# A change to a kernel

A Trainium2 kernel in raw Bass. Each change is traced through the code before it is run; then its result is given, and at the end why.

## The inputs

From the reference program:

~~~python
kernel_name = 'mk_adaln_d1_jaxref_r8_f4a0f6'
~~~

The reference program's inputs, by name, type and shape:

~~~text
L0_attn_x: float32 [2, 1024, 256]
L0_attn_Wq: float32 [256, 2048]
L0_attn_bq: float32 [2048]
L0_attn_Wk: float32 [256, 2048]
L0_attn_bk: float32 [2048]
L0_attn_Wv: float32 [256, 2048]
L0_attn_bv: float32 [2048]
L0_attn_Wo: float32 [2048, 256]
L0_attn_bo: float32 [256]
L0_ffn_wq_gate: int32 [704, 256]
L0_ffn_s_gate: float32 [704]
L0_ffn_wq_up: int32 [704, 256]
L0_ffn_s_up: float32 [704]
L0_ffn_wq_down: int32 [256, 704]
L0_ffn_s_down: float32 [256]
L0_c: float32 [2, 256]
L0_wmod: float32 [256, 1536]
~~~

## The kernel

This version passes the check below. Parts that the changes do not touch are left out, as marked.

~~~python
from contextlib import ExitStack
import numpy as np
import concourse.bass as bass
from concourse import mybir
F32 = mybir.dt.float32
F32R = mybir.dt.float32r
BF16 = mybir.dt.bfloat16
I32 = mybir.dt.int32
ALU = mybir.AluOpType
ACT = mybir.ActivationFunctionType
AX = mybir.AxisListType.X
P = 128
# ... lines 13 to 17 left out
KT = DIM // P
NQ = SEQ // P
NTT = TOK // P
CH = 512
NCH = TOK // CH
HM = (HID + P - 1) // P
HLAST = HID - (HM - 1) * P
FULL = HM - 1
PAIRS = HEADS // 2
UNITS = 2 * BATCH
TILES = UNITS * NQ
SQUARE = 32
EPS = 1e-5
SCALE = DH ** -0.5
WHOLE = 256.0
ZERO_POINT = 128.0
MASKED = -3.0e38
COL_BQ, COL_BK, COL_BV = 0, HEADS, 2 * HEADS
COL_C = 3 * HEADS
COL_SG = COL_C + BATCH * KT
COL_SU = COL_SG + HM
COL_SD = COL_SU + HM
NCOLS = COL_SD + KT
SROWS = NCOLS - COL_SG
MOD_SA, MOD_CA, MOD_SB, MOD_CB, MOD_GA, MOD_GB = (KT * j for j in range(6))
LATE_PAIRS = [(which, p) for p in range(HM // 2) for which in range(2)]
DOWN_PAIRS = HM // 2
GU = 8
GU_F32 = 4
NORMAL_AT = {6: 2}
EARLY_NORMAL_AT = {9: 3}
TURN_AT = {7: (4,), 8: (5,), 13: (6,), 14: (7,)}
LOW_AT = {0: (2,), 1: (3,), 8: (4, 5), 14: (6,), 15: (7,)}
PAUSE_AT = {1: 1}
OUT_TILES = [(2 * n, 2) for n in range(NTT // 2 - 2)] + [(n, 1) for n in range(NTT - 4, NTT)]
ORDER = [0, 7, 1, 6, 2, 5, 3, 4]
P_AT = [0, 1, 9, 11, 0, 3, 9, 13]
P_BLOCKS = 18
ALL_UNITS = PAIRS * UNITS
SIDE = (7, 6, 5)
SIDE_STEPS = [s for s in range(NQ) if ORDER[s] in SIDE]
# ... lines 59 to 65 stand in the diff
    here = T_GROUPS if u != ALL_UNITS - 1 else [(t + 4) // 4 for t in ORDER]
# ... lines 67 to 112 stand in the diff
    TENSOR_PLAN: """turn:6.0- turn:7.0- turn:7.1- make:P0- make:P1- xn2:0 xn2:1 make:W00- make:W01- make:W10- make:W11-
        xn2:2 xn2:3 ffn:0 ffn:1 ffn:2 ffn:3 ffn:4 ffn:5""",
    SCALAR_PLAN: """exp:7- turn:6.0- turn:7.0- turn:7.1- silu_table:0 high:P0- normal:0 normal:1 normal:2 normal:3
        normal:4 normal:5 normal:6 normal:7 high:P1- h2out:0 h2out:1 h2out:2 silu:0 h2out:3 silu:1 gu:0 silu:2 gu:1 silu:3 gu:2
# ... lines 117 to 125 stand in the diff
    plan = last.get(u, {}).get(plan, plan)
    for token in plan.split():
        what, name = token.rstrip("+-").split(":")
        v = u + {"+": 1, "-": -1}.get(token[-1], 0)
        if what == "split":
            which = "QKVO".index(name)
            n = v // UNITS + (which != WO)
            if v % UNITS == (0 if which == WO else 2) and n < PAIRS and v < ALL_UNITS:
                out.append((what, which, n))
        elif name[0] in "LDXB":
            kind = {"L": "late", "D": "down", "X": "width", "B": "bias"}[name[0]]
            out.append((what, v, (kind, int(name[1:] or 0))))
        elif what in ("float", "largest", "moments", "newton", "normal", "ffn", "silu", "gu", "xn", "xout", "xlow",
                      "gates", "bias", "gated", "xn2", "h2out", "silu_table", "mods"):
            out.append((what, v, (int(name),)))
        elif name[0] in "KQ":
            if 1 <= v < ALL_UNITS:
                out.append((what, v, ("qk", v, int(name[0] == "K"), int(name[1]))))
# ... lines 144 to 151 stand in the diff
                out.append((what, v, piece))
        elif v == -1 and name[0] == "P":
            out.append((what, v, ("v", 0, 2 + int(name[1]))))
        elif 0 <= v < ALL_UNITS:
            if name[0] == "P":
                out.append((what, v, ("pv", v, int(name[1]))))
            elif name[0] == "W":
                out.append((what, v, ("wo", v, int(name[1]), int(name[2]))))
            else:
                out.append((what, v, tuple(int(x) for x in name.split("."))))
    return out
FIRST_QK = [("qk", 0, 1, 0), ("qk", 0, 0, 0), ("qk", 0, 1, 1), ("qk", 0, 0, 1)]
FIRST_V = [("v", 0, 0), ("v", 0, 1)]
BEFORE_LOOP = FIRST_QK + FIRST_V + [piece for what, _, piece in unit_plan(TENSOR_PLAN, 0) if what == "make"]
PIECES = FIRST_QK + FIRST_V + [piece for u in range(ALL_UNITS + 1) for what, _, piece in unit_plan(TENSOR_PLAN, u)
                               if what == "make"]
PIECE_AT = {piece: n for n, piece in enumerate(PIECES)}
RANK = {piece: sum(other[0] == piece[0] for other in PIECES[:n]) for piece, n in PIECE_AT.items()}
PER_PASS = {"qk": 4 * UNITS, "v": 2 * UNITS, "pv": 2 * UNITS, "wo": 4 * UNITS, "gate": 0, "bias": 0, "late": 0, "down": 0, "width": 0}
PIECES_PER_PASS = sum(PER_PASS.values())
class Span:
    def __init__(self, first, last, i=None):
        self.i = i
        self.units = range(first, last) if i is None else range(first + UNITS, last + UNITS)
    def work(self, plan):
        return [x for u in self.units for x in unit_plan(plan, u)]
    def count(self, n, per_round):
        return n if self.i is None else self.i * per_round + (n - per_round)
    def pieces(self, piece):
        return self.count(PIECE_AT[piece] + 1, PIECES_PER_PASS)
    def rank(self, piece, more=0):
        return self.count(RANK[piece] + more, PER_PASS[piece[0]])
    def bank(self, piece):
        return PIECE_AT[piece] % 2
    def before(self, piece):
        n = PIECE_AT[piece]
        return PIECES[n - 2] if n >= 2 else None
    def tiles(self, u, step):
        return self.count(u * NQ + step, TILES)
    def passes(self, n):
        return self.count(n, 1)
    def groups(self, u, step, more=0):
        return self.count(u * T_UNIT + first_group(u, step) + more, UNITS * T_UNIT)
    def swaps(self, piece, earlier=0):
        return self.count((RANK[piece] - 4 - earlier) // 2 * 32 + 32, PER_PASS["qk"] // 2 * 32)
    def cosines(self, piece):
        return self.count(RANK[piece] - 3, PER_PASS["qk"])
    def sides(self, u, step, more=0):
        return self.count(u * N_SIDE + sum(s < step for s in SIDE_STEPS) + more, UNITS * N_SIDE)
    def units_done(self, u, each=1):
        return self.count((u + 1) * each, UNITS * each)
def unit_batch(u):
    return u // 2 % BATCH
def build(nc, x, wq, bq, wk, bk, wv, bv, wo, bo, wq_gate, s_gate, wq_up, s_up, wq_down, s_down, c, wmod,
          cos, sin, out):
    with ExitStack() as ctx:
        def sem(name):
            return ctx.enter_context(nc.semaphore(name))
        base = (nc.sbuf_base + 31) // 32 * 32
        KB = 1024
        A_HTH, A_HTL, A_Y = 0, 16 * KB, 32 * KB
        A_QK, A_V, A_PT = 48 * KB, 80 * KB, 112 * KB
        A_W, A_ROPE, A_RAW, A_P, A_SMALL = 148 * KB, 172 * KB, 188 * KB, 194 * KB, 194 * KB + 512 * P_BLOCKS
        A_WO, A_O = A_W + 12 * KB, A_W + 16 * KB
        A_SIDE = nc.sbuf_usable_end // 32 * 32 - base - 14 * KB - 512
        small_at = [A_SMALL]
        def at(name, offset, shape, dt):
            return nc.alloc_sbuf_tensor_at(name, shape, dt, offset=base + offset)
        def small(name, shape, dt):
            size = int(np.prod(shape[1:])) * (2 if dt == BF16 else 4)
            t = at(name, small_at[0], shape, dt)
            small_at[0] += (size + 31) // 32 * 32
            return t
        hT_hi = at("hT_hi", A_HTH, [P, KT, TOK], F32R)
        hT_lo = at("hT_lo", A_HTL, [P, KT, TOK], F32R)
        y = at("y", A_Y, [P, NTT, DIM], F32)
        qk_hi = at("qk_hi", A_QK, [P, 2, 2, SEQ], F32R)
        qk_lo = at("qk_lo", A_QK + 16 * KB, [P, 2, 2, SEQ], F32R)
        qk_cos = at("qk_cos", A_QK + 16 * KB, [P, 2, 2, SEQ], F32)
        v_hi = at("v_hi", A_V, [P, BATCH, NQ, 2 * DH], F32R)
        v_lo = at("v_lo", A_V + 16 * KB, [P, BATCH, NQ, 2 * DH], F32R)
        pT_hi = at("pT_hi", A_PT, [P, NQ + 1, CH], F32R)
        pT_lo = at("pT_lo", A_PT + 18 * KB, [P, NQ + 1, CH], F32R)
        w_hi = at("w_hi", A_W, [P, 3, KT, 2 * DH], F32R)
        w_lo = at("w_lo", A_W + 6 * KB, [P, 3, KT, 2 * DH], F32R)
        wo_hi = at("wo_hi", A_WO, [P, 2, DIM], F32R)
        wo_lo = at("wo_lo", A_WO + 2 * KB, [P, 2, DIM], F32R)
        o_hi = at("o_hi", A_O, [P, 2, CH], F32R)
        o_lo = at("o_lo", A_O + 4 * KB, [P, 2, CH], F32R)
        cos_sb = at("cos_sb", A_ROPE, [P, SEQ], F32)
        sin_sb = at("sin_sb", A_ROPE + 4 * KB, [P, SEQ], F32)
        straight = at("straight", A_ROPE + 8 * KB, [P, 2, CH], F32)
        swapped = at("swapped", A_ROPE + 12 * KB, [P, 2, CH], F32)
        w_raw = at("w_raw", A_RAW, [P, 3, KT, 2 * DH], F32)
        wo_raw = at("wo_raw", A_RAW + 4 * KB, [P, 2, DIM], F32)
# ... lines 247 to 253 stand in the diff
        cols = small("cols", [P, NCOLS], F32)
        bq_s = small("bq_s", [P, HEADS], F32)
        tanh_c = small("tanh_c", [P, BATCH * KT], F32)
        silu_c = small("silu_c", [P, BATCH * KT], F32)
        mod = small("mod", [P, 6 * KT, BATCH], F32)
        sign = small("sign", [P, 2 * KT, BATCH], F32)
        magnitude = small("magnitude", [P, 2 * KT, BATCH], F32)
        bn = small("bn", [P, NTT, 6], F32)
        mv = small("mv", [P, NTT, 2], F32)
        var = small("var", [P, NTT], F32)
        root = small("root", [P, NTT], F32)
        rstd = small("rstd", [P, NTT], F32)
        newton = small("newton", [P, NTT], F32)
        neg_max = small("neg_max", [P, NQ], F32)
        row_sum = small("row_sum", [P, 2, NQ], F32)
        inv_sum = small("inv_sum", [P, 2, NQ], F32)
        assert small_at[0] <= A_SIDE, (small_at[0], A_SIDE)
        x_in = at("x_in", A_QK, [P, NTT, DIM], F32)
        wmod_a = at("wmod_a", A_QK + 24 * KB, [P, KT, 4, DIM], F32)
        xn = at("xn", A_PT, [P, NTT, DIM], F32)
        h32 = at("h32", A_PT + 28 * KB, [P, 4, CH], F32)
        wmod_g = at("wmod_g", A_V + 8 * KB, [P, KT, 2, DIM], F32)
        wo_all = at("wo_all", A_Y, [P, HEADS, DIM], F32)
        straight_b = at("straight_b", A_V + 24 * KB, [P, 2, CH], F32)
        swapped_b = at("swapped_b", A_V + 28 * KB, [P, 2, CH], F32)
        b_rows = at("b_rows", A_P, [3 * HEADS, P], F32)
        c_rows = at("c_rows", A_P + 512, [BATCH * KT, P], F32)
        s_rows = at("s_rows", A_O + 1024, [SROWS, P], F32)
        bo_wide = at("bo_wide", A_O, [P, DIM], F32)
        x2 = at("x2", A_QK, [P, NTT, DIM], F32)
        int_main = [at("int_gate", A_HTH, [P, 4, DIM], I32), at("int_up", A_HTH + 8 * KB, [P, 4, DIM], I32)]
        f_main = [at("f_gate", A_HTH, [P, 4, DIM], F32), at("f_up", A_HTH + 8 * KB, [P, 4, DIM], F32)]
        int_rest = at("int_rest", A_HTL, [P, 2, HM - 4, DIM], I32)
        f_rest = at("f_rest", A_HTL, [P, 2, HM - 4, DIM], F32)
        int_down = at("int_down", A_RAW, [P, KT, HM * P], I32)
        f_down = at("f_down", A_RAW, [P, KT, HM * P], F32)
        wg_hi = at("wg_hi", A_ROPE, [P, KT, 2 * HID], F32R)
        wg_full = [at("gate_full", A_V, [P, KT, HM * P], F32), at("up_full", A_V + 16 * KB, [P, KT, FULL * P], F32)]
        wd_hi = at("wd_hi", A_W, [P, HM, DIM], F32R)
        def late_parts(which, first, size):
# ... lines 294 to 300 left out
        wd_full = at("wd_full", A_QK + 16 * KB, [P, HM, DIM], F32)
        h2_32 = [at("h2_32a", A_HTH + 4 * KB, [P, 2, CH], F32), at("h2_32b", A_HTH + 12 * KB, [P, 2, CH], F32),
                 at("h2_32c", A_V + 8 * KB, [P, 2, CH], F32), at("h2_32d", A_V + 12 * KB, [P, 2, CH], F32)]
        g_row = [at("ga_row", A_V + 22 * KB, [P, BATCH, DIM], F32), at("gb_row", A_QK + 22 * KB, [P, BATCH, DIM], F32)]
        xn2 = [at("xn2_0", A_HTL + 4 * KB, [P, 4, DIM], F32), at("xn2_1", A_HTL + 12 * KB, [P, 4, DIM], F32),
               at("xn2_2", A_V + 24 * KB, [P, 4, DIM], F32), at("xn2_3", A_V + 28 * KB, [P, 4, DIM], F32)]
        gu = [at("gu_a", A_ROPE + 11 * KB, [P, 2, CH], F32), at("gu_b", A_PT + 32 * KB, [P, 2, CH], F32)]
        gu_hi = at("gu_hi", A_PT, [P, GU, CH], F32R)
        gu_lo = at("gu_lo", A_PT + 2 * KB * GU, [P, GU, CH], F32R)
        gated = at("gated", A_ROPE + 11 * KB, [P, DIM], F32)
        silu_g = at("silu_g", A_P + 4 * KB, [P, 2, CH], F32)
        guess = small("guess", [P, NTT], I32)
        shift_x2 = small("shift_x2", [P, NTT], F32)
        largest = small("largest", [P, 7], F32)
        largest_rest, largest_last = largest[:, 2:4], largest[:, 4:6]
# ... lines 316 to 318 left out
        assert small_at[0] <= A_SIDE, (small_at[0], A_SIDE)
# ... lines 320 to 362 left out
        side_written = {t: sem(f"side_written{t}") for t in SIDE}
        side_landed = {t: sem(f"side_landed{t}") for t in SIDE}
        side_hi_ready = {t: sem(f"side_hi_ready{t}") for t in SIDE}
        side_ready = {t: sem(f"side_ready{t}") for t in SIDE}
# ... lines 367 to 458 left out
        def _(sp):
            def load_w(j, n):
# ... lines 461 to 464 left out
                sp.dma_start(w_buffers[j][0], src).then_inc(raw_ready[j], 16)
            def load_x(n):
                sp.dma_start(x_in[:, 4 * n:4 * n + 4, :], x_t[:, 4 * n:4 * n + 4, :]).then_inc(x_ready[n], 16)
            def load_mod(j, part, done):
                sp.dma_start(wmod_a[:, :, j, :], wmod_t[:, :, part, :]).then_inc(done, 16)
            sp.dma_start(c_rows[:, :], c.rearrange("b (k p) -> (b k) p", p=P)).then_inc(c_ready, 16)
            load_x(0)
            load_x(1)
            load_mod(0, 0, wmod_a_ready)
            load_mod(1, 1, wmod_a_ready)
            for n, src in enumerate((bq, bk, bv)):
                sp.dma_start(b_rows[n * HEADS:n * HEADS + HEADS, :], src.rearrange("(h d) -> h d", d=DH))\
                    .then_inc(b_rows_ready, 16)
            load_w(WK, 0)
            load_w(WQ, 0)
            load_x(2)
            load_x(3)
            sp.dma_start(cos_sb[:, :], cos).then_inc(tables_ready, 16)
            sp.dma_start(sin_sb[:, :], sin).then_inc(tables_ready, 16)
            load_w(WV, 0)
            load_mod(2, 3, wmod_b_ready)
            load_mod(3, 4, wmod_b_ready)
            for j, part in enumerate((2, 5)):
                sp.dma_start(wmod_g[:, :, j, :], wmod_t[:, :, part, :]).then_inc(wmod_b_ready, 16)
            sp.wait_ge(zeroed, 1)
            for src, r0 in ((s_gate, 0), (s_up, HM)):
                sp.dma_start(s_rows[r0:r0 + HM - 1, :], src[0:(HM - 1) * P].rearrange("(m p) -> m p", p=P))\
                    .then_inc(s_rows_ready, 16)
                sp.dma_start(s_rows[r0 + HM - 1:r0 + HM, 0:HLAST],
                             src[(HM - 1) * P:HID].rearrange("(a p) -> a p", a=1)).then_inc(s_rows_ready, 16)
            sp.dma_start(s_rows[2 * HM:SROWS, :], s_down.rearrange("(k p) -> k p", p=P)).then_inc(s_rows_ready, 16)
            def swap_halves(ps, piece):
                q = RANK[piece] % 2
                src, dst = rope_buffers(piece)
                sp.wait_ge(straight_ready, ps.rank(piece, 1))
                if RANK[piece] >= 6:
                    sp.nop(nofuse=True)
                    sp.wait_ge(qk_ready, ps.rank(piece, -1))
                half = DH // 2
                for a, b in ((0, half), (half, 0)):
                    sp.dma_start(dst[a:a + half, q, :], src[b:b + half, q, :])\
                        .then_inc(first_swapped[RANK[piece]] if piece in FIRST_QK else swapped_ready[q], 16)
            def move_squares(ps, u, step):
                t = ORDER[step]
                sp.wait_ge(squares_ready, ps.sides(u, step, 1))
# ... lines 510 to 515 stand in the diff
                for j in range(P // SQUARE):
                    sp.dma_start(dst[j * SQUARE:j * SQUARE + SQUARE, :, :], src[j]).then_inc(side_landed[t], 16)
            def run(ps):
                for u in ps.units:
                    n = u // UNITS + 1
                    for what, _, piece in unit_plan(SYNC_PLAN, u):
                        if what == "swap":
                            swap_halves(ps, piece)
                        elif what == "side":
                            move_squares(ps, u, *piece)
                        else:
                            move_back(ps, u, *piece)
                    if n < PAIRS and u % UNITS == 1:
                        for j, shared in ((WK, WK), (WQ, WQ), (WV, WO)):
                            sp.wait_ge(w_ready[shared], ps.passes(n))
                            load_w(j, ps.passes(n))
                    if n < PAIRS and u % UNITS == 2:
                        sp.wait_ge(w_ready[WV], ps.passes(n + 1))
                        load_w(WO, ps.passes(n))
            for piece in FIRST_QK:
                swap_halves(Span(0, 0), piece)
            sp.dma_start(bo_wide[:, :], bo.rearrange("(a n) -> a n", a=1).broadcast_to([P, DIM]))\
                .then_inc(wo_all_ready, 16)
            sp.dma_start(wo_all[:, :, :], wo_t).then_inc(wo_all_ready, 16)
            sp.wait_ge(w_ready[WV], 1)
            load_w(WO, 0)
            run(Span(0, 1))
            with sp.Fori(0, LAST) as i:
                run(Span(1, 1 + UNITS, i))
            sp.wait_ge(piece_made, PIECE_AT[("qk", ALL_UNITS - 3, 0, 1)] + 1)
            for n, src in enumerate((wq_gate, wq_up)):
                sp.dma_start(int_main[n][:, :, :], src[0:4 * P, :].rearrange("(m p) d -> p m d", p=P))\
                    .then_inc(ints_ready[n], 16)
                sp.dma_start(int_rest[:, n, 0, :], src[4 * P:5 * P, :]).then_inc(ints_ready[2], 16)
                sp.dma_start(int_rest[0:HLAST, n, 1, :], src[5 * P:HID, :]).then_inc(ints_ready[2], 16)
            run(Span(ALL_UNITS - 3, ALL_UNITS - 2))
            for j in range(4):
                sp.wait_ge(w_ready[j], PAIRS)
            down_src = wq_down.rearrange("(k p) h -> p k h", p=P)
            sp.dma_start(int_down[:, :, 0:HID], down_src).then_inc(ints_ready[3], 16)
            sp.dma_start(int_down[:, :, HID:HM * P], down_src[:, :, FULL * P:HID]).then_inc(ints_ready[3], 16)
# ... lines 557 to 562 stand in the diff
            sp.wait_ge(scores_ready, ALL_UNITS * NQ)
            load_x2(2)
            load_x2(3)
            for first, size in OUT_TILES:
                sp.wait_ge(out_ready, first + size)
                sp.dma_start(out_t[:, first:first + size, :], y[:, first:first + size, :]).then_inc(stored, 16)
            sp.wait_ge(stored, 16 * len(OUT_TILES))
        @block.gpsimd
        def _(pool):
            pool.memset(s_rows[:, :], 0.0).then_inc(zeroed, 1)
            pool.memset(largest[:, :], 0.0).then_inc(largest_cleared, 1)
            pool.memset(ident[:, :], 0.0).then_inc(pool_chain, 1)
            pool.memset(mask_wide[:, :], 0.0).then_inc(pool_chain, 1)
            pool.wait_ge(pool_chain, 2)
            pool.affine_select(out=ident[:, :], in_=ident[:, :], compare_op=ALU.not_equal, fill=1.0, base=0,
                               pattern=[[-1, P]], channel_multiplier=1).then_inc(consts_ready, 1)
            pool.affine_select(out=mask_wide[:, SEQ - P:SEQ], in_=mask_wide[:, SEQ - P:SEQ], compare_op=ALU.is_ge,
                               fill=MASKED, base=0, pattern=[[-1, P]], channel_multiplier=1).then_inc(mask_ready, 1)
            def w_low(j, n):
                raw, hi, lo = w_buffers[j]
                pool.wait_ge(w_hi_ready[j], n + 1)
                pool.tensor_tensor(lo, raw, hi.bitcast(F32), ALU.subtract).then_inc(w_ready[j], 1)
            def rotate(ps, piece):
                _, unit, which, chunk = piece
                q = RANK[piece] % 2
                pool.wait_ge(swapped_ready[q], ps.swaps(piece))
                at_ = slice(chunk * CH, chunk * CH + CH)
                pool.tensor_tensor(swapped[:, q, :], swapped[:, q, :], sin_sb[:, at_], ALU.mult).then_inc(rotated, 1)
                pool.wait_ge(cos_ready, ps.cosines(piece))
                pool.wait_ge(rotated, ps.rank(piece, 1))
                pool.tensor_tensor(swapped[:, q, :], swapped[:, q, :], qk_cos[:, unit % 2, which, at_], ALU.add).then_inc(qk_sum, 1)
            def qk_low(ps, piece):
                _, unit, which, chunk = piece
                pool.wait_ge(qk_hi_ready, ps.rank(piece, 1))
                hi, lo = qk_at(unit % 2, which, chunk * CH, CH)
                pool.tensor_tensor(lo, swapped[:, RANK[piece] % 2, :], hi.bitcast(F32), ALU.subtract).then_inc(qk_ready, 1)
            def side_low(ps, u, step):
                t = ORDER[step]
                if u == 0:
                    pool.wait_ge(hT_ready, GROUPS4)
                pool.wait_ge(side_hi_ready[t], ps.units_done(u))
                pool.tensor_tensor(turned_at(t, 0, t + 1)(pT_lo).rearrange("p k (i c) -> p k i c", c=SQUARE), from_squares(side_p[t], t)[:, t::-1, :, :],
                                   turned_at(t, 0, t + 1)(pT_hi).bitcast(F32).rearrange("p k (i c) -> p k i c", c=SQUARE),
                                   ALU.subtract).then_inc(side_ready[t], 1)
# ... lines 607 to 613 left out
            def run(ps):
                for what, x, piece in ps.work(POOL_PLAN):
                    if what == "rotate":
                        rotate(ps, piece)
                    elif what == "low":
                        qk_low(ps, piece)
                    elif what == "side":
                        side_low(ps, x, *piece)
                    elif what == "bias":
                        pool.wait_ge(attn_bias_ready, 2)
                        pool.tensor_copy(y[:, 1:NTT, :], y[:, 0, None, :].broadcast_to([P, NTT - 1, DIM])).then_inc(y_added, 1)
                    else:
                        w_low(x, ps.passes(piece))
            run(Span(0, 1))
            with pool.Fori(0, LAST) as i:
                run(Span(1, 1 + UNITS, i))
            run(Span(1 + LAST * UNITS, ALL_UNITS + 1))
# ... lines 631 to 639 left out
            def gate_wo():
                hi, lo = wo_hi[:, 1, :], wo_lo[:, 1, :]
                pool.wait_ge(piece_made, PIECE_AT[("wo", ALL_UNITS - 3, 1, 1)] + 1)
# ... lines 643 to 649 left out
            pool.wait_ge(y_added, 1 + 4 * (ALL_UNITS - 2))
# ... lines 651 to 673 left out
            pool.wait_ge(y_added, 1 + 4 * (ALL_UNITS - 1))
# ... lines 675 to 682 left out
            for n in range(NCH * HM - 2):
# ... lines 684 to 689 left out
                low = gu_lo[:, n % GU, :]
                if size == HLAST:
                    low = gu_hi[HLAST:P, n % GU, :]
                    pool.wait_ge(gu_split, n)
                pool.tensor_tensor(low, gu_at(n, size), gu_hi[0:size, n % GU, :].bitcast(F32), ALU.subtract)\
# ... lines 695 to 698 left out
        def _(act):
# ... lines 700 to 702 left out
            def qk_out(ps, piece):
# ... lines 704 to 710 left out
                act.nop(nofuse=True)
# ... lines 712 to 779 left out
            first = Span(0, 0)
# ... lines 781 to 801 left out
            def turn_out(ps, u, step, j):
                k0, k1 = groups_of(ORDER[step])[j]
                act.wait_ge(turned, ps.groups(u, step, j + 1))
                nc.scalar.activation(
                    turned_at(ORDER[step], k0, k1)(pT_hi),
                    ps_t[:, (first_group(u, step) + j) % 2, 0:(k1 - k0) * P].rearrange("p (k q) -> p k q", q=P),
                    ACT.Copy).then_inc(pT_hi_ready, 1)
            def side_high(ps, u, step):
                t = ORDER[step]
                act.wait_ge(side_landed[t], ps.units_done(u, 16 * SIDE_DMAS))
# ... lines 812 to 815 left out
            def exponentials(ps, u, step):
                t = ORDER[step]
                act.wait_ge(max_ready, ps.tiles(u, step + 1))
                if u * NQ + step > 3:
                    act.wait_ge(turned, ps.groups(*divmod(u * NQ + step - 2, NQ)))
                    if has_side(*divmod(u * NQ + step - 3, NQ)):
# ... lines 822 to 885 left out
            def do(ps, what, x, piece):
                if what == "exp":
# ... lines 888 to 890 left out
                elif what == "side":
                    side_high(ps, x, *piece)
                elif what == "split":
# ... lines 894 to 896 left out
                elif what == "float":
# ... lines 898 to 915 left out
            def run(ps):
                for work in ps.work(SCALAR_PLAN):
                    do(ps, *work)
            run(Span(0, 1))
            with act.Fori(0, LAST) as i:
                run(Span(1, 1 + UNITS, i))
            run(Span(1 + LAST * UNITS, ALL_UNITS + 1))
# ... lines 923 to 935 left out
        def _(dve):
# ... lines 937 to 942 left out
            def norm(src, dst, tiles, tile_ready, done):
                moments(src, tiles, tile_ready)
                reciprocal_roots(tiles)
                normalise(src, dst, tiles, done)
            def moments(src, tiles, tile_ready):
# ... lines 948 to 1011 left out
            def qk_cosine(ps, piece):
# ... lines 1013 to 1016 left out
                dve.nop(nofuse=True)
# ... lines 1018 to 1044 left out
            first = Span(0, 0)
# ... lines 1046 to 1052 left out
            cosine(2)
            qk_add(first, FIRST_QK[2])
            first_low(1)
            v_low(first, ("v", 0, 2))
            cosine(3)
            qk_add(first, FIRST_QK[3])
            first_low(2)
            v_low(first, ("v", 0, 3))
            first_low(3)
            dve.wait_ge(mask_ready, 1)
            def bias_row(ps, piece):
                dve.wait_ge(piece_made, ps.pieces(piece))
                dve.wait_ge(wo_all_ready, 32)
                more = bo_wide[:, :]
                if piece[1] == 1:
                    dve.wait_ge(attn_bias_ready, 1)
                    more = y[:, 0, :]
                nc.vector.tensor_tensor(y[:, 0, :], ps_r[:, ps.bank(piece), 0:DIM], more, ALU.add)\
                    .then_inc(attn_bias_ready, 1)
            def gate_columns():
                gains(1)
                dve.wait_ge(cols_ready, 3)
                gates, scaled = mod[:, MOD_GA:MOD_GB + KT, :], mod[:, MOD_GB:MOD_GB + KT, :]
                nc.vector.tensor_scalar(sign[:, :, :], gates, 0.0, 2.0, ALU.is_ge, ALU.mult)
                link(nc.vector.scalar_tensor_tensor(magnitude[:, :, :], gates, -1.0, gates, ALU.mult, ALU.max))
                link(nc.vector.tensor_scalar(magnitude[:, :, :], magnitude[:, :, :], 0.25, None, ALU.max))
                link(nc.vector.scalar_tensor_tensor(gates, sign[:, :, :], -1.0, magnitude[:, :, :], ALU.add, ALU.mult))
                nc.vector.tensor_tensor(scaled, scaled, cols[:, COL_SD:COL_SD + KT, None].broadcast_to([P, KT, BATCH]),
                                        ALU.mult).then_inc(gates_ready, 1)
            def turn_low(ps, u, step, j):
                t = ORDER[step]
                k0, k1 = groups_of(t)[j]
                if u * T_UNIT + first_group(u, step) + j == 1:
                    dve.wait_ge(hT_ready, GROUPS4)
                dve.wait_ge(pT_hi_ready, ps.groups(u, step, j + 1))
                nc.vector.tensor_tensor(
                    turned_at(t, k0, k1)(pT_lo),
                    ps_t[:, (first_group(u, step) + j) % 2, 0:(k1 - k0) * P].rearrange("p (k q) -> p k q", q=P),
                    turned_at(t, k0, k1)(pT_hi).bitcast(F32), ALU.subtract).then_inc(pT_ready, 1)
            def side_squares(ps, u, step):
                t = ORDER[step]
# ... lines 1094 to 1102 stand in the diff
            def wo_add(ps, piece):
                _, u, chunk, j = piece
                if RANK[piece] == 0:
                    dve.wait_ge(y_added, 1)
                if j == 0:
                    nc.vector.reciprocal(inv_sum[:, u % 2, 4 * chunk:4 * chunk + 4],
                                         row_sum[:, u % 2, 4 * chunk:4 * chunk + 4]).then_inc(inv_ready, 1)
                    dve.wait_ge(inv_ready, ps.count(RANK[piece] // 2 + 1, PER_PASS["wo"] // 2))
                dve.wait_ge(piece_made, ps.pieces(piece))
                total = y
                if u == ALL_UNITS - 1:
                    dve.wait_ge(x2_ready, 3 + chunk)
                    total = x2
                for s in range(2):
                    t = 4 * chunk + 2 * j + s
                    tt = unit_batch(u) * NQ + t
                    ins = nc.vector.scalar_tensor_tensor(
                        total[:, tt, :], ps_r[:, ps.bank(piece), s * DIM:s * DIM + DIM], inv_sum[:, u % 2, t:t + 1],
                        total[:, tt, :], ALU.mult, ALU.add)
                ins.then_inc(y_added, 1)
            def x2_moments(n):
                tiles = range(4 * n, 4 * n + 4)
                if n < 2:
                    dve.wait_ge(x2_ready, n + 1)
                else:
                    dve.wait_ge(y_added, 1 + 4 * (ALL_UNITS - 1) + 2 * (n - 1))
                for t in tiles:
                    last = nc.vector.bn_stats(bn[:, t, :], x2[:, t, :])
                link(last)
                for t in tiles:
                    last = nc.vector.bn_aggr(mv[:, t, :], bn[:, t, :])
                link(last)
                part = slice(tiles[0], tiles[-1] + 1)
                link(nc.vector.tensor_scalar(var[:, part], mv[:, part, 1], EPS, None, ALU.add))
            def x2_roots(n):
                part = slice(4 * n, 4 * n + 8)
                root_of = guess[:, part].bitcast(F32)
                link(nc.vector.tensor_scalar(guess[:, part], var[:, part].bitcast(I32), 1, None, ALU.arith_shift_right))
                link(nc.vector.tensor_scalar(guess[:, part], guess[:, part], -1.0, float(0x5f3759df), ALU.mult, ALU.add))
                for step in range(3):
# ... lines 1143 to 1148 left out
            def row_max(ps, u, step):
                t = ORDER[step]
                dve.wait_ge(scores_ready, ps.tiles(u, step + 1))
                dve.nop(nofuse=True)
# ... lines 1153 to 1156 left out
            def weights_max(which):
                dve.wait_ge(largest_cleared, 1)
                dve.wait_ge(wf_ready[which], 1)
                if which < 2:
                    nc.vector.tensor_reduce(largest[:, which:which + 1], f_main[which][:, :, :].rearrange("p m d -> p (m d)"),
# ... lines 1162 to 1166 left out
                else:
                    link(nc.vector.tensor_reduce(largest[:, 6:7], f_down[:, :, :].rearrange("p k h -> p (k h)"), AX, ALU.max,
                                                 apply_absolute_value=True))
                    nc.vector.tensor_reduce(largest_of[:, :], largest[:, :], AX, ALU.max).then_inc(largest_ready, 1)
# ... lines 1171 to 1187 left out
            def do(ps, what, x, piece):
                if what == "max":
                    row_max(ps, x, *piece)
                elif what == "largest":
# ... lines 1192 to 1194 left out
                elif what == "side":
                    side_squares(ps, x, *piece)
                elif what == "moments":
# ... lines 1198 to 1208 left out
                elif what == "split":
# ... lines 1210 to 1212 left out
            def run(ps):
                for work in ps.work(VECTOR_PLAN):
                    do(ps, *work)
            run(Span(0, 1))
            with dve.Fori(0, LAST) as i:
                run(Span(1, 1 + UNITS, i))
            run(Span(1 + LAST * UNITS, ALL_UNITS + 1))
# ... lines 1220 to 1245 left out
        def _(pe):
# ... lines 1247 to 1257 left out
            def wait_bank(ps, piece):
                old = ps.before(piece)
# ... lines 1260 to 1286 left out
            def make(ps, piece):
# ... lines 1288 to 1307 left out
                elif piece[0] == "pv":
# ... lines 1309 to 1312 left out
                    step = max(s for s in range(NQ) if ORDER[s] // 4 == chunk)
                    pe.wait_ge(pT_ready, ps.groups(u, step + 1))
                    for t in SIDE if chunk == 1 and u != ALL_UNITS - 1 else ():
                        pe.wait_ge(side_ready[t], ps.units_done(u))
# ... lines 1317 to 1354 left out
                else:
# ... lines 1356 to 1360 left out
                    if u == ALL_UNITS - 1 and j == 0 and chunk == 0:
# ... lines 1362 to 1368 left out
            def scores(ps, u, step):
                t = ORDER[step]
# ... lines 1371 to 1382 left out
            def turn(ps, u, step, j):
                t = ORDER[step]
# ... lines 1385 to 1435 left out
            for n, piece in enumerate(FIRST_QK):
                pe.wait_ge(hT_ready, KT * (n // 2) + KT)
                make(Span(0, 0), piece)
            pe.wait_ge(w_ready[WV], 1)
            for piece in FIRST_V:
                make(Span(0, 0), piece)
# ... lines 1442 to 1457 left out
            def do(ps, what, x, piece):
                if what == "scores":
                    scores(ps, x, *piece)
# ... lines 1461 to 1468 left out
                else:
                    make(ps, piece)
            def run(ps):
                for work in ps.work(TENSOR_PLAN):
                    do(ps, *work)
            run(Span(0, 1))
            pe.wait_ge(hT_ready, GROUPS4)
            with pe.Fori(0, LAST) as i:
                run(Span(1, 1 + UNITS, i))
            run(Span(1 + LAST * UNITS, ALL_UNITS))
            def down(n, j, wide_weights):
                pe.wait_ge(gu_split, n * HM + HM)
                if n == 0:
                    pe.wait_ge(y_added, 1 + 4 * ALL_UNITS)
# ... lines 1483 to 1501 left out
            def gate_up(n, wide_weights):
# ... lines 1503 to 1507 left out
                if n < 2:
                    pe.wait_ge(exp_ready, (ALL_UNITS - 1) * NQ + 7 + n)
# ... lines 1510 to 1529 left out
            def chunks(wide_weights):
                ending = Span(ALL_UNITS, ALL_UNITS + 1)
                for what, x, piece in ending.work(TENSOR_PLAN):
# ... lines 1533 to 1561 left out
def rotary_tables():
    inv_freq = np.float32(1.0) / (10000.0 ** (np.arange(0, DH, 2) / DH)).astype(np.float32)
    freqs = np.arange(SEQ, dtype=np.float32)[None, :] * inv_freq[:, None]
    cos = np.cos(freqs.astype(np.float64)).astype(np.float32)
    sin = np.sin(freqs.astype(np.float64)).astype(np.float32)
    return np.concatenate([cos, cos]), np.concatenate([-sin, sin])
# ... lines 1568 to 1570 left out
def kernel(**inputs):
# ... lines 1572 to 1575 left out
    cos, sin = rotary_tables()
    for name, a in [(n, inputs[n]) for n in INPUTS] + [("rotary_cos", cos), ("rotary_sin", sin)]:
# ... lines 1578 to 1584 left out
~~~

## The check

Each version is built for the chip and then run in the instruction-level simulator with its race detector on. The run must end, and the outputs must be finite and agree with the reference within bounds. A version can fail by a data race, a semaphore race, a deadlock, NaN or inf, wrong values, a read of memory that it has not written, or a refusal by the build. The simulator fills memory that was never written with NaN and refuses most reads of bytes that still belong to an earlier tile.

## Change 1, to the kernel above

~~~diff
--- before.py
+++ after.py
@@ -59,7 +59,7 @@
 N_SIDE = len(SIDE)
 SIDE_DMAS = P // SQUARE
 def has_side(u, step):
-    return step in SIDE_STEPS and u != ALL_UNITS - 1
+    return step in SIDE_STEPS and u < ALL_UNITS - 1
 T_GROUPS = [0 if s in SIDE_STEPS else (t + 4) // 4 for s, t in enumerate(ORDER)]
 T_UNIT = sum(T_GROUPS)
 def first_group(u, step):
@@ -67,46 +67,46 @@
     return sum(here[:step])
 T_TOTAL = (ALL_UNITS - 1) * T_UNIT + first_group(ALL_UNITS - 1, NQ)
 WQ, WK, WV, WO = range(4)
-TENSOR_PLAN = """make:K0+ make:Q0+ scores:0 turn:6.0- turn:7.0- scores:1 scores:2 turn:7.1- make:P0- turn:0.0
-        make:K1+ scores:3 make:Q1+ scores:4 make:P1- make:W00- turn:2.0 scores:5 make:W01- make:W10- turn:4.0
-        scores:6 make:W11- make:V0 scores:7 make:V1"""
+TENSOR_PLAN = """make:K0+ make:Q0+ scores:0 turn:6.0- turn:7.0- scores:1 scores:2 turn:7.1- make:P0- turn:0.0 make:K1+
+        scores:3 make:Q1+ scores:4 make:P1- make:W00- turn:2.0 scores:5 make:W01- make:W10- turn:4.0 scores:6
+        make:W11- make:V0 scores:7 make:V1"""
 SCALAR_PLAN = """out:K0+ exp:7- out:Q0+ turn:6.0- exp:0 side:5- turn:7.0- turn:7.1- split:V exp:1 exp:2 high:P0- turn:0.0
-        high:K0+ out:K1+ high:Q0+ out:Q1+ exp:3 split:K exp:4 split:Q high:K1+ high:P1- turn:2.0 high:Q1+
-        side:1 exp:5 turn:4.0 exp:6 high:V0 side:3 split:O high:V1"""
+        high:K0+ out:K1+ high:Q0+ out:Q1+ exp:3 split:K exp:4 split:Q high:K1+ high:P1- turn:2.0 high:Q1+ side:1
+        exp:5 turn:4.0 exp:6 high:V0 side:3 split:O high:V1"""
 VECTOR_PLAN = """cos:K0+ cos:Q0+ max:0 turn:6.0- max:1 turn:7.0- max:2 turn:7.1- low:P0- side:1 turn:0.0 cos:K1+ max:3
-        cos:Q1+ max:4 side:3 low:P1- sum:W00- turn:2.0 max:5 split:Q sum:W01- sum:W10- turn:4.0 sum:W11- max:6 side:5 low:V0
-        max:7 low:V1"""
-POOL_PLAN = """rotate:K0+ side:5- rotate:Q0+ low:K0+ low:Q0+ split:V rotate:K1+ rotate:Q1+ split:K low:K1+ low:Q1+ side:1
-        side:3 split:O"""
+        cos:Q1+ max:4 side:3 low:P1- sum:W00- turn:2.0 max:5 split:Q sum:W01- sum:W10- turn:4.0 sum:W11- max:6
+        side:5 low:V0 max:7 low:V1"""
+POOL_PLAN = """rotate:K0+ side:5- rotate:Q0+ low:K0+ low:Q0+ split:V rotate:K1+ rotate:Q1+ split:K low:K1+ low:Q1+
+        side:1 side:3 split:O"""
 SYNC_PLAN = """swap:K0+ swap:Q0+ side:1 swap:K1+ swap:Q1+ back:1 side:3 back:3 side:5 back:5"""
 PLANS_0 = {
     TENSOR_PLAN: """make:P0- make:P1- mods:1 scores:0 xn:4 make:K0+ xn:5 scores:1 make:Q0+ xn:6 xn:7 scores:2 scores:3
         make:B0 turn:0.0 make:B1 scores:4 make:K1+ turn:2.0 scores:5 make:Q1+ make:V0
-        turn:4.0 scores:6 make:V1 scores:7""",
+        turn:4.0 scores:6 make:V1 turn:5.0 scores:7 turn:5.1""",
     SCALAR_PLAN: """exp:0 out:K0+ xout:4 xout:5 exp:1 out:Q0+ xout:6 xout:7 exp:2 turn:0.0 exp:3 high:K0+ high:Q0+
-        exp:4 out:K1+ turn:2.0 out:Q1+ side:1 exp:5 turn:4.0 high:V0 high:V1 high:K1+ exp:6 split:O side:3 high:Q1+""",
+        exp:4 out:K1+ turn:2.0 out:Q1+ side:1 exp:5 turn:4.0 high:V0 high:V1 high:K1+ turn:5.0 exp:6 split:O side:3 turn:5.1 high:Q1+""",
     VECTOR_PLAN: """max:0 cos:K0+ max:1 xlow:4 cos:Q0+ xlow:5 max:2 side:1 max:3 xlow:6 xlow:7 turn:0.0 sum:B0 sum:B1
         max:4 gates:0 cos:K1+ turn:2.0 side:3 max:5 cos:Q1+
-        turn:4.0 side:5 max:6 low:V0 low:V1 max:7""",
+        turn:4.0 side:5 max:6 low:V0 low:V1 max:7 turn:5.0 turn:5.1""",
     POOL_PLAN: """rotate:K0+ rotate:Q0+ low:K0+ low:Q0+ rotate:K1+ rotate:Q1+ low:K1+ low:Q1+ side:1 side:3 bias:0 split:O"""}
 PLANS_30 = {
     TENSOR_PLAN: """make:K0+ make:Q0+ scores:0 turn:6.0- turn:7.0- scores:1 scores:2 turn:7.1- make:P0- turn:0.0
         make:K1+ scores:3 make:Q1+ scores:4 make:P1- make:W00- turn:2.0 scores:5 make:W01- make:W10- turn:4.0 make:L0 make:W11-
-        make:L1 scores:6 make:L2 make:L3 scores:7 make:L4 make:L5""",
-    SCALAR_PLAN: """out:K0+ exp:7- out:Q0+ turn:6.0- exp:0 side:5- turn:7.0- turn:7.1- float:3 exp:1 exp:2 high:P0- turn:0.0
+        make:L1 scores:6 make:L2 make:L3 turn:5.0 scores:7 make:L4 turn:5.1 make:L5""",
+    SCALAR_PLAN: """out:K0+ exp:7- out:Q0+ turn:6.0- exp:0 side:5- side:7- turn:7.0- turn:7.1- float:3 exp:1 exp:2 high:P0- turn:0.0
         high:K0+ out:K1+ high:Q0+ out:Q1+ exp:3 exp:4 high:K1+ high:P1- turn:2.0 high:Q1+
-        side:1 exp:5 turn:4.0 out:L0 out:L1 out:L2 out:L3 exp:6 side:3 out:L4 out:L5""",
-    VECTOR_PLAN: """cos:K0+ cos:Q0+ largest:0 max:0 turn:6.0- max:1 turn:7.0- max:2 turn:7.1- low:P0- side:1 turn:0.0 cos:K1+ max:3
+        side:1 exp:5 turn:4.0 out:L0 out:L1 out:L2 turn:5.0 out:L3 exp:6 side:3 turn:5.1 out:L4 out:L5""",
+    VECTOR_PLAN: """cos:K0+ cos:Q0+ side:7- largest:0 max:0 turn:6.0- max:1 turn:7.0- max:2 turn:7.1- low:P0- side:1 turn:0.0 cos:K1+ max:3
         cos:Q1+ max:4 side:3 low:P1- sum:W00- turn:2.0 max:5 sum:W01- sum:W10- largest:1 turn:4.0 max:6 sum:W11- side:5 largest:2 max:7
-       """}
+        turn:5.0 turn:5.1"""}
 PLANS_31 = {
     TENSOR_PLAN: """make:K0+ make:Q0+ scores:0 turn:6.0- turn:7.0- scores:1 scores:2 turn:7.1- make:P0- turn:0.0
         make:P1- scores:3 turn:1.0 make:W00- make:X scores:4 turn:1.1 turn:2.0 make:W01- scores:5 make:D0 turn:3.0
         make:W10- turn:3.1 turn:4.0 make:W11- scores:6 make:D1 turn:5.0 scores:7 make:D2 turn:5.1""",
-    SCALAR_PLAN: """out:K0+ exp:7- turn:6.0- exp:0 out:Q0+ side:5- turn:7.0- turn:7.1- high:P0- turn:0.0 exp:1 exp:2
+    SCALAR_PLAN: """out:K0+ exp:7- turn:6.0- exp:0 out:Q0+ side:5- side:7- turn:7.0- turn:7.1- high:P0- turn:0.0 exp:1 exp:2
         high:P1- turn:1.0 turn:1.1 exp:3 turn:2.0 exp:4 gated:0 out:D0 turn:3.0
         exp:5 turn:3.1 turn:4.0 out:D1 exp:6 turn:5.0 out:D2 turn:5.1""",
-    VECTOR_PLAN: """largest:3 max:0 turn:6.0- turn:7.0- turn:7.1- max:1 low:P0- max:2 turn:0.0 moments:0
+    VECTOR_PLAN: """side:7- largest:3 max:0 turn:6.0- turn:7.0- turn:7.1- max:1 low:P0- max:2 turn:0.0 moments:0
         low:P1- max:3 sum:W00- turn:1.0 width:X max:4 turn:1.1 turn:2.0 sum:W01- max:5 turn:3.0 sum:W10- turn:3.1 turn:4.0
         sum:W11- max:6 max:7 turn:5.0 turn:5.1"""}
 ENDING = {
@@ -117,9 +117,9 @@
         silu:4 gu:3 silu:5 gu:4""",
     VECTOR_PLAN: """turn:6.0- turn:7.0- turn:7.1- moments:1 newton:0 low:P0- low:P1- sum:W00- sum:W01-
         sum:W10- sum:W11- moments:2 ffn:0 ffn:1 moments:3 ffn:2 newton:2 ffn:3 ffn:4 ffn:5"""}
-UNIT_29 = {SCALAR_PLAN: """out:K0+ exp:7- out:Q0+ turn:6.0- exp:0 side:5- turn:7.0- turn:7.1- exp:1 exp:2 high:P0- turn:0.0
+UNIT_29 = {SCALAR_PLAN: """out:K0+ exp:7- out:Q0+ turn:6.0- exp:0 side:5- side:7- turn:7.0- turn:7.1- exp:1 exp:2 high:P0- turn:0.0
         high:K0+ out:K1+ high:Q0+ out:Q1+ exp:3 float:0 exp:4 high:K1+ high:P1- turn:2.0 float:1 high:Q1+
-        side:1 exp:5 turn:4.0 exp:6 high:V0 side:3 float:2 high:V1"""}
+        side:1 exp:5 turn:4.0 exp:6 high:V0 side:3 float:2 turn:5.0 high:V1 turn:5.1"""}
 def unit_plan(plan, u):
     out = []
     last = {0: PLANS_0, ALL_UNITS - 3: UNIT_29, ALL_UNITS - 2: PLANS_30, ALL_UNITS - 1: PLANS_31, ALL_UNITS: ENDING}
@@ -144,8 +144,10 @@
             elif v == ALL_UNITS and what in ("make", "out") and name[1] == "0":
                 out.append((what, v, ("gate", "KQ".index(name[0]))))
         elif what in ("side", "back"):
-            if 0 <= v < ALL_UNITS - 1:
+            if v >= 0 and has_side(v, int(name)):
                 out.append((what, v, (int(name),)))
+        elif what == "turn" and v >= 0 and has_side(v, int(name[0])):
+            continue
         elif name[0] == "V":
             piece = ("v", 2 * (v // UNITS) + 1 + v % UNITS // 2, v % 2 * 2 + int(name[1]))
             if v >= 0 and piece[1] < 2 * PAIRS:
@@ -247,7 +249,7 @@
         probs = at("probs", A_P, [P, P_BLOCKS * P], F32)
         squares = at("squares", A_SIDE, [P, NQ * P], F32)
         side_p = {7: at("side_p7", A_SIDE + 4 * KB, [P, 8 * P], F32), 6: at("side_p6", A_SIDE + 8 * KB, [P, 7 * P], F32),
-                  5: at("side_p5", A_SIDE + 8 * KB + 7 * KB // 2, [P, 6 * P], F32)}
+                  5: at("side_p5", A_SIDE + 8 * KB + 7 * KB // 2, [P, 6 * P], F32), 4: at("side_p4", A_SIDE + 4 * KB, [P, 5 * P], F32)}
         side_out = [nc.dram_tensor(f"side_out{t}", [P, (t + 1) * P], F32).ap() for t in SIDE]
         ident = small("ident", [P, P], F32)
         mask_wide = small("mask_wide", [P, SEQ], BF16)
@@ -510,6 +512,10 @@
                 sp.dma_start(side_out[SIDE.index(t)], squares[:, 0:(t + 1) * P]).then_inc(side_written[t], 16)
             def move_back(ps, u, step):
                 t = ORDER[step]
+                for v, other in ((u, 7), ) if t == 4 else ((u - 1, 4 if t == 7 and 4 in SIDE else t), ):
+                    if v >= 0:
+                        sp.wait_ge(side_ready[other], ps.units_done(v))
+                        sp.nop(nofuse=True)
                 sp.wait_ge(side_written[t], ps.units_done(u, 16))
                 dst = side_p[t][:, 0:(t + 1) * P].rearrange("p (i f) -> p i f", i=P // SQUARE)
                 src = side_out[SIDE.index(t)].rearrange("(i p) (j f) -> j p i f", p=SQUARE, j=P // SQUARE)
@@ -557,6 +563,7 @@
             run(Span(ALL_UNITS - 2, ALL_UNITS - 1))
             def load_x2(n):
                 sp.dma_start(x2[:, 4 * n:4 * n + 4, :], x_t[:, 4 * n:4 * n + 4, :]).then_inc(x2_in_ready[n], 16)
+            run(Span(ALL_UNITS - 1, ALL_UNITS))
             sp.wait_ge(scores_ready, (ALL_UNITS - 1) * NQ)
             load_x2(0)
             load_x2(1)
@@ -1094,9 +1101,7 @@
                 dve.wait_ge(exp_ready, ps.tiles(u, step + 1))
                 v, before = (u, SIDE_STEPS[SIDE_STEPS.index(step) - 1]) if step != SIDE_STEPS[0] else (u - 1, SIDE_STEPS[-1])
                 if v >= 0:
-                    dve.wait_ge(side_landed[ORDER[before]], ps.units_done(v, 16 * SIDE_DMAS))
-                if u > 0:
-                    dve.wait_ge(side_ready[t], ps.units_done(u - 1))
+                    dve.wait_ge(side_written[ORDER[before]], ps.units_done(v, 16))
                 nc.vector.transpose(from_squares(squares, t),
                                     probs[:, P_AT[step] * P:(P_AT[step] + t + 1) * P]
                                     .rearrange("p (k j c) -> p k j c", k=t + 1, c=SQUARE)).then_inc(squares_ready, 1)
~~~

### Trace

1. The hunks in order.
   - `has_side` becomes `u < ALL_UNITS - 1`.
   - Four of the base plans are re-wrapped. PLANS_0, PLANS_30 and UNIT_29 gain `turn:5.0`/`turn:5.1`. PLANS_30, PLANS_31 and UNIT_29 gain `side:7-`.
   - `unit_plan` filters side/back through `has_side` and skips some turns.
   - `side_p` gains key 4, over the bytes of `side_p7`.
   - `move_back` gains a wait on `side_ready` and a nop.
   - The sync queue gains `run(Span(ALL_UNITS - 1, ALL_UNITS))`.
   - `side_squares` loses its waits on `side_landed[before]` and `side_ready[t]`, and gains one on `side_written[before]`.

2. Sizes. `w_hi` takes 6 KB, so KT=2 and DH=128. `qk_hi` takes 16 KB, so SEQ=1024 and NQ=8. UNIT_29 is keyed at ALL_UNITS-3, so ALL_UNITS=32 and UNITS=4. ORDER `[0,7,1,6,2,5,3,4]` with SIDE (7,6,5) gives SIDE_STEPS 1, 3, 5. `has_side` differs from before only for u of 32 or more.

3. Do the new tokens change any instruction stream? `turn:5.0` at u=0, 29 or 30 has v equal to u, and `has_side(v, 5)` is true, so `continue` drops it. `turn:6.0-` and `turn:7.x-` name steps outside SIDE_STEPS and stay. In unit 31, `turn:1.0`, `3.0` and `5.0` give `has_side(31, ..)` false and stay. In ENDING, `turn:6.0-` has v=31 and stays. `turn:6.0-` at u=0 would have v=-1 and reaches no branch that appends. `side:7-` gives `has_side(v, 7)` false and appends nothing. `side:5-` at u=31 has v=30 and stays. The three engines of a turn therefore see equal lists, and T_GROUPS still gives 0 at side steps.

4. Did re-wrapping reorder anything? TENSOR_PLAN still reads `turn:0.0 make:K1+ scores:3`. In SCALAR_PLAN `high:Q1+ side:1 exp:5` keeps its order, as do `max:6 side:5` in VECTOR_PLAN and `low:Q1+ side:1` in POOL_PLAN. The dictionaries are keyed by the new strings themselves. Nothing moves.

5. `side_p[4]` is 5*128*4 = 2560 bytes at A_SIDE+4 KB, inside the 4 KB of `side_p7`. The side area ends at 11.5+3 = 14.5 KB, exactly the reserved 14 KB + 512. No printed loop uses tile 4, since `for t in SIDE` excludes it. Overlapping placement by `at` is already how `qk_lo` and `qk_cos` share bytes.

6. The new `run(Span(31, 32))`. `swap:K0+` has v=32, outside `1 <= v < ALL_UNITS`, and the gate branch takes only make/out. Sides and backs are filtered. n=31//4+1=8, so no weight loads. It emits nothing.

7. `move_back` in numbers. `4 in SIDE` is false, so the tuple is (u-1, t). At u=0 it gives v=-1 and no wait. In the loop at u=5, i=0 (true unit 1), `units_done(4)` is 0*4+(5-4)=1, one pool increment. At u=8, i=6 (unit 28), v=7 gives 24+4=28, which is units 0 to 27. At u=30 it is 30. All agree with one `side_ready[t]` increment per unit.

8. Who may still be reading `side_p[t]` when unit u's four DMAs overwrite it? The scalar `side_high(u-1)` and the pool `side_low(u-1)`. The pool waits `side_hi_ready[t]` and only then increments `side_ready[t]`, which the sync queue now waits for itself. That also orders the new `side_landed[t]` increments after the scalar wait for unit u-1, so no increment can fill another unit's count.

9. Can this wait close a cycle? `back:1` of u needs the pool's `side:1` of u-1, at the end of that unit's pool work. Of the sync queue's work, what precedes it there needs swaps, weight loads and landings up to u-1, all issued earlier. `back:5` of u needs pool `side:5-` in unit u, behind `rotate:K0+`, whose swap heads SYNC_PLAN in u. Of the sync queue's work, the scalar `side:5-` itself waits only for `back:5` of u-1. Formerly the vector engine demanded the same counts even before producing the squares, so the new demand comes later, not sooner. No cycle appears.

10. `squares` reuse. One buffer serves steps 1, 3, 5 and 1 of the next unit. Its only printed reader is the DMA in `move_squares`, which adds 16 to `side_written[t]`. The transpose at (u,3) waits `side_written[7] >= 16(u+1)`. At (u,1) it waits `side_written[5] >= 16u`. In the loop at u=5, i=0, v=4 gives 80-64=16, right. The Trainium skill (the DMA page) says the full count means that all data has landed, so the source has been read. The next unit's DMA on that semaphore is issued only after `move_back` has waited for this count, so two transfers never share it in flight.

11. Harder question: `side_out[t]` in DRAM. Unit u's `move_squares` overwrites what `move_back` of u-1 reads, and the dropped vector waits used to cover this. The sync queue's issue order is not completion, and `move_squares` waits only for `squares_ready`. One chain goes through exp. `side_squares(u,step)` waits `exp_ready >= tiles(u, step+1)`. For step 1, exp of (u,1) runs on the scalar queue after `side:1` of u-1, which had waited `side_landed[7] >= 64u`. For step 3, `side:3` of u-1 sits after `exp:6` of u-1, ahead of exp of (u,3). For step 5, `side:5-` in unit u sits after `exp:0` and before `exp:1`, ahead of exp of (u,5). So landed, scalar wait, exp, vector transpose, `squares_ready`, DMA is a complete semaphore chain.

12. Edges of that chain. Unit 0's scalar list has `side:1 exp:5 ... side:3`, and its step 5 is taken by `side:5-` in unit 1 before `exp:1`. UNIT_29 and PLANS_30 hold `side:5-` right after `exp:0`. Unit 31 writes no `side_out`. The loop body is the same list. The chain holds on first, middle and last trips.

13. Did the vector engine need `side_ready` for anything else? Its `turn_low` writes `pT_lo`. 36 blocks (9*4) hold the 1+..+8=36 triangular blocks, though the helper `turned_at` is left out. Tile 7's place passes to turns only in unit 31, where `turn:1.0` follows `make:P1-` on the tensor queue. That make waited `side_ready`, and the vector engine learns of it through `turned` and `pT_hi_ready`.

14. `probs` reuse goes by `squares_ready` in scalar lines partly left out, and the diff does not alter that count.

15. Weighing. The plan edits emit the same instructions, and the real change is the replaced waits. The riskiest access is the `side_out[t]` overwrite of step 11, closed by `dve.wait_ge(exp_ready, ps.tiles(u, step + 1))` behind the scalar's `act.wait_ge(side_landed[t], ...)`. The `side_p` overwrite is closed by the new `sp.wait_ge(side_ready[other], ...)`. No fault was found, so the forecast is a pass.

Verdict before the run: it passes the check (chance of passing: 93 in 100).

### Result

The version passed the check.

## Why change 1 passed

A near version deadlocked:

~~~text
DeadlockException: Deadlock detected!
simulate(): machine quiescent with 17 timeline(s) still parked — deadlock:
  core 0 I-1017: parked on SemWait { wait: SyncWait { sync_type: semaphore, id: 158, ant_name: Some("side_hi_ready7"), wait_mode: sem_ge_imm, wait_value: Some(33), wait_reg: None }, receive_overhead_ns: 35 }
  core 0 I-2159: parked on SemWait { wait: SyncWait { sync_type: semaphore, id: 147, ant_name: Some("turned"), wait_mode: sem_ge_imm, wait_value: Some(189), wait_reg: None }, receive_overhead_ns: 8 }
[cut]
~~~

From that version to this one:

~~~diff
--- before.py
+++ after.py
@@ -60,5 +60,5 @@
 SIDE_DMAS = P // SQUARE
 def has_side(u, step):
-    return step in SIDE_STEPS and u != ALL_UNITS - 1
+    return step in SIDE_STEPS and u < ALL_UNITS - 1
 T_GROUPS = [0 if s in SIDE_STEPS else (t + 4) // 4 for s, t in enumerate(ORDER)]
 T_UNIT = sum(T_GROUPS)
~~~

The place most easily broken is unit index 32. Pool runs `Span(1 + LAST * UNITS, ALL_UNITS + 1)`, which includes u=32, and the printed part of `ENDING` has no Pool entry, so `last.get(u, {}).get(plan, plan)` hands u=32 the base `POOL_PLAN`. Its `side:1` and `side:3` have v=32.

The old bound `0 <= v < ALL_UNITS - 1` dropped them. The new test is `v >= 0 and has_side(v, int(name))`. It drops them only because `has_side` now says `u < ALL_UNITS - 1`.

With `!=`, `has_side(32, 1)` is true. Pool then emits `side_low(32, 1)`, whose wait is `side_hi_ready[7] >= units_done(32)` = 33. The vector and scalar engines make side work for units 0 to 30 only, so the count stops at 31. The message names exactly `side_hi_ready7` with 33.

Pool's later work, `gate_wo` included, then never runs. The wait on `turned` for 189 (186 + 3, inside unit 31) is likely downstream of that; the linking lines are left out.

The deciding rule comes from the code and the message: a wait needs increments that add up to at least its value. The replaced side waits also hold, through `side_landed`, `exp_ready` and `squares_ready`.

On a chip. No chip run of this version is shown, and a pass in the simulator leaves that open.

The trace in hindsight. The forecast was right. Steps 7 to 12 decided it, and their counts recompute: 1, 28 and 30 for `side_ready`, 16 for `side_written[5]`.

The gap is unit 32 on Pool. Step 2 noted that `has_side` differs "only for u of 32 or more", and step 6 followed v=32 on the sync queue alone. Pool's `side:1` and `side:3` at v=32, the only tokens for which the new operator matters, were never traced. Step 15's claim of the same instructions was therefore unproved there, though true.

Step 14 and part of step 13 rest on left-out lines. The pass settles, for the simulator, the doubts on cycles and on reuse of `squares` and `side_out`.

To carry over. When an explicit upper bound on a unit index is replaced by a shared predicate, evaluate the predicate at every index each engine's span produces, including the one past the last, and compare each resulting wait value with the total of its increments.
